# A change to a kernel

A Trainium2 kernel in raw Bass. Each change is traced through the code before it is run; then its result is given, and at the end why.

## The inputs

From the reference program:

~~~python
kernel_name = 'mk_xattn_ffn_d1_seqx_r2_d04c1f'
~~~

The reference program's inputs, by name, type and shape:

~~~text
x: float32 [8, 512, 512]
ctx_1024: float32 [8, 77, 512]
mask_BxSxS2_bk1: bool [8, 512, 77]
L0_xattn_W_merge: float32 [512, 512]
L0_xattn_b_merge: float32 [512]
L0_ffn_sim_matrix: float32 [512, 16]
L0_ffn_gates: float32 [16]
L0_ffn_q_proj: float32 [16, 512, 64]
L0_ffn_k_proj: float32 [16, 512, 64]
L0_ffn_v_proj: float32 [16, 512, 64]
L0_ffn_o_proj: float32 [16, 64, 512]
~~~

## The kernel

This version passes the check below. Parts that the changes do not touch are left out, as marked.

~~~python
from contextlib import ExitStack
import concourse.bass as bass
from concourse import mybir
ALU = mybir.AluOpType
ACT = mybir.ActivationFunctionType
AX = mybir.AxisListType
F32 = mybir.dt.float32
F32R = mybir.dt.float32r
U8 = mybir.dt.uint8
U32 = mybir.dt.uint32
P = 128
NEG_INF = -1.0e9
CAUSAL_FILL = -1.0e30
LN_EPS = 1e-5
NORM_FLOOR = 1e-12
HEAD_SCALE = 0.125
LEAD = 17
LATE_QK = 2
QK_T_AT = ({15: 0, 18: 1, 31: 2, 34: 3},
           {15: 0, 18: 1, 26: 2, 32: 3})
SCORES_AT = ({18: 0, 20: 1, 34: 2, 36: 3},
             {18: 0, 20: 1, 28: 2, 33: 3})
INVERT_AT = ({19: 0, 21: 1, 35: 2, 37: 3},
            {19: 0, 21: 1, 29: 2, 34: 3})
PROBS_T_AT = ({21: 0, 23: 1, 37: 2, 39: 3},
              {21: 0, 23: 1, 30: 2, 34: 3})
SCALE_AT = ({20: 0, 22: 1, 36: 2, 38: 3}, {20: 0, 22: 1, 30: 2, 34: 3})
GATES_T_AT = {11: 0, 29: 1}
SPREAD_SLOT = 16
SPREAD_1_SLOT = 3
LAST_SPREAD_AT = {31: (0, 1), 34: (2,), 36: (3,)}
VALUES_AT = ({25: 0, 41: 1}, {25: 0, 35: 1})
MIX_AT = ({26: (0, 0), 27: (0, 1), 28: (0, 2), 29: (0, 3),
# ... lines 34 to 36 left out
MIX_LO_AT = tuple({k + 1: job for k, job in at.items()} for at in MIX_AT)
PROJECT_AT = ({k + 2: job + ((0, 1),) for k, job in MIX_AT[0].items()},
# ... lines 39 to 41 left out
STORE_Y_AT = ({31: 0, 33: 1, 47: 2, 48: 3}, {38: 0, 39: 1, 47: 2, 48: 3})
Y_AT = ({31: 0, 32: 1, 47: 2, 48: 3},
        {38: 0, 39: 1, 41: 2, 42: 3})
GATES_1_SLOT, GATES_3_SLOT = 0, 1
ADD_AT = {0: (), 1: (0, 1), 2: (2,), 3: (3,), 4: (4,), 5: (5,), 6: (6,), 7: (7,)}
SUM_SLOT, NORM_SLOT, H_T_SLOT = 2, 4, 6
X1_HIGH_SLOT, X1_MOMENTS_SLOT, X1_SCORE_SLOT, X1_INV_SLOT, X1_LOW_SLOT = 2, 3, 4, 5, 6
SLICE_SLOT = 6
G_AT = {17: 0, 19: 1, 21: 2, 23: 3}
G_OUT_AT = 24
CENTRE_AT, CTX_T_AT = 21, {22: (0,), 23: (2,)}
X1_LEAD = 5
CTX_1_SLOT, SCORE_4_SLOT, ATT_4_SLOT = 1, 3, 4
WO_AT = {9 + 2 * n: n for n in range(8)}
WO_LOAD_AT = {5: 0, 11: 1}
RESID_SLOT = 25
class Seq:
    def __init__(self):
        self.base, self.k, self.static = 0, 0, 0
    def step(self):
        self.k += 1
        return self.base + self.k
    def now(self):
        return self.base + self.k
    def bank(self):
        return (self.static + self.k - 1) % 2
    def enter(self, turn, per):
        assert per % 2 == 0
        self.first = self.base + self.k
        self.base, self.static, self.k = self.first + per * turn, self.first, 0
    def leave(self, per, turns):
        assert self.k == per, (self.k, per)
        self.base = self.static = self.first + per * turns
        self.k = 0
def products(a, b):
    return ((a[0], b[0]), (a[0], b[1]), (a[1], b[0]))
def cross_attention_then_experts_kernel(nc, x, x_t, ctx_in, mask, merge_t, bias, sim, gates, w_qkv, w_o, out):
    B, S, D = x.shape
    C = ctx_in.shape[1]
    E = sim.shape[1]
    DH = w_qkv.shape[2] // E // 3
    TILES = S // P
    KC = D // P
    Q3 = 3 * DH
    PW = 2 * Q3
    PAIRS = E // 2
    SLOTS = TILES * PAIRS
    OC = E * DH // P
    CP = C + 1
    N_TILES = B * TILES
    W_COLS = w_qkv.shape[1] * w_qkv.shape[2]
    assert TILES == 4 and KC == 4 and PAIRS == 8 and DH == 64 and SLOTS == 32 and B == 8 and CP % 2 == 0
    x2_dram = nc.dram_tensor("x2_scratch", (B, S, D), F32, kind="Internal").ap()
    gates_dram = nc.dram_tensor("gates_scratch", (B, 2, E, 2 * P), F32, kind="Internal").ap()
    merge_dram = nc.dram_tensor("merge_scratch", (TILES, 2, P, D), F32, kind="Internal").ap()
    whole = ExitStack()
    with whole:
        def sb(name, shape, dt=F32):
            return whole.enter_context(nc.sbuf_tensor(name, shape, dt))
        def ps(name):
            return whole.enter_context(nc.psum_tensor(name, [P, 512], F32))
        def sem(name):
            return whole.enter_context(nc.semaphore(name))
        def pair(name, shape):
            return (sb(name + "_hi", shape, F32R), sb(name + "_lo", shape, F32R))
        W_CHUNK = E + W_COLS // KC
        with ExitStack() as under:
            def raw(name, shape):
                return under.enter_context(nc.sbuf_tensor(name, shape, F32))
# ... lines 111 to 116 left out
            XT = [raw(f"XT{p}", [P, D]) for p in range(2)]
# ... lines 118 to 121 left out
        V = pair("V", [P, TILES, 2, DH])
# ... lines 123 to 126 left out
        W_raw = W_raw[:].rearrange("p (c n) -> p c n", c=KC)
        Wv = [w[:].rearrange("p (c n) -> p c n", c=KC) for w in Wqkv]
        simn = [w[:, :, 0:E] for w in Wv]
        G = (sb("G_hi", [CP, D], F32R), G_lo_over)
# ... lines 131 to 135 left out
        neg_sig = sb("neg_sig", [P, E])
        neg_half = sb("neg_half", [P, TILES])
        eps = sb("eps", [P, 1])
        ctxT = sb("ctxT", [P, KC, 2, CP], F32R)
        MASK = sb("MASK", [P, X1_LEAD, C], U8)
        limit = [sb(f"limit{p}", [P, C]) for p in range(2)]
        sc = [sb(f"sc{p}", [P, C]) for p in range(2)]
# ... lines 143 to 148 left out
        x1_scale = [sb(f"x1_scale{p}", [P, 1]) for p in range(2)]
# ... lines 150 to 154 left out
        H = sb("H", [P, D])
        hT = [(sb(f"hT{p}_hi", [P, D], F32R), hT_lo_over[p]) for p in range(2)]
# ... lines 157 to 167 left out
        RW = sb("RW", [P, TILES, E])
# ... lines 169 to 189 left out
        xt_first = [XT[0][:], XT[1][:], probs[0][:], probs[1][:], spare_wo[:, 4, :]]
        x1_parts = [hT[n % 2] for n in range(TILES)] + [[part[:, 0:D] for part in probsT_all]]
# ... lines 192 to 194 left out
        sim_f = scratch[0][:, 0:KC * E].rearrange("p (c e) -> p c e", c=KC)
        sim_sq = scratch[0][:, KC * E:2 * KC * E].rearrange("p (c e) -> p c e", c=KC)
        sim_ss, sim_rn, gate_e, half_e = [scratch[0][:, (2 * KC + n) * E:(2 * KC + n + 1) * E] for n in range(4)]
        ones_f, causal_f = scratch[1][:, 0:P], scratch[1][:, P:2 * P]
        psQ = [ps(f"psQ{k}") for k in range(4)]
        psT = [ps(f"psT{k}") for k in range(2)]
        psM = ps("psM")
# ... lines 202 to 204 left out
        ld_xt = [sem(f"ld_xt{n}") for n in range(X1_LEAD)]
# ... lines 206 to 215 left out
        sim_squared, sim_summed, sim_floored = sem("sim_squared"), sem("sim_summed"), sem("sim_floored")
        sim_rooted, sim_normed, sim_hi = sem("sim_rooted"), sem("sim_normed"), sem("sim_hi")
        sim_lo = sem("sim_lo")
        w_hi, w_lo = sem("w_hi"), sem("w_lo")
# ... lines 220 to 223 left out
        x1_var_ready, x1_scale_ready = sem("x1_var_ready"), sem("x1_scale_ready")
        limit_ready = sem("limit_ready")
# ... lines 226 to 234 left out
        pow_done, norm_done = sem("pow_done"), sem("norm_done")
        h_ready = sem("h_ready")
        moved, moved_hi, moved_lo = sem("moved"), sem("moved_hi"), sem("moved_lo")
# ... lines 238 to 249 left out
        own_done = sem("own_done")
        MOVES, HIS, OWN_STEPS = 24, 14, 4 * (3 + 5) + 4
        LOOP = B - 4
        PLACED = 32
        def bodies(eng, body, seqs):
            body(0, True, False)
            body(1, True, True)
            with eng.Fori(0, LOOP) as n:
                for s, per in seqs:
                    s.enter(n, per)
                body(n + 2, True, True)
                for s, per in seqs:
                    s.leave(per, LOOP)
            body(B - 2, True, True)
            body(B - 1, True, True)
            body(B, False, True)
        def is_first(b):
            return isinstance(b, int) and b == 0
        def live(n, limit_n):
            return not isinstance(n, int) or n < limit_n
        def job_lists(k, b, qkv, lead):
            j, g = divmod(k, PAIRS)
            prepare = qkv and live(TILES * b + j + 1, N_TILES)
            cross = qkv and live(TILES * b + j + X1_LEAD, N_TILES)
            own = k >= LEAD
            return j, g, prepare, cross, (qkv if own else lead), (b if own else b - 1)
        def first_col(g):
            return E if g == 0 else 0
        def last_batch(ab):
            return isinstance(ab, int) and ab == B - 1
        def job(places, k, b):
            own = k >= LEAD
            at = places[last_batch(b if own else b - 1)]
            return at.get(k if own else SLOTS + k)
        def tile_copies(k, b, qkv, lead):
            late = k <= LATE_QK
            if not (lead if late else qkv):
                return None
            return QK_T_AT[last_batch(b - 1 if late else b)].get(SLOTS + k if late else k)
        def bank_jobs(k, b, qkv, lead):
            j, g, prepare, cross, attn, ab = job_lists(k, b, qkv, lead)
            return (["probs"] * (attn and job(PROBS_T_AT, k, b) is not None)
                    + ["ctx"] * (2 * (is_first(b) and k == CTX_1_SLOT))
                    + ["score"] * (is_first(b) and k == SCORE_4_SLOT)
                    + ["sum"] * (prepare and g == SUM_SLOT)
                    + ["score"] * (cross and g == X1_SCORE_SLOT)
                    + ["h"] * (prepare and g == H_T_SLOT)
                    + ["qk"] * (tile_copies(k, b, qkv, lead) is not None)
                    + ["gates"] * (qkv and k in GATES_T_AT)
                    + ["ctx"] * (qkv and k in CTX_T_AT and live(b + 2, B)))
        def score_bank(i, ab):
            return psQ[0] if i == 3 and last_batch(ab) else psM
        def value_bank(h, ab):
            return psQ[1] if h == 1 and last_batch(ab) else psM
        def project_banks(h, ab):
            return (psQ[2], psQ[3]) if h == 1 and last_batch(ab) else (psO, psM)
        def place(i):
            return slice((1 - i % 2) * P, (2 - i % 2) * P)
        def keys_of(half, i):
            blocks = 2 * (i - i % 2) + 3
            return half.rearrange("p (s l) -> p s l", l=P)[:, 1 - i % 2:blocks:2, :]
        def v_twice(i):
            return nat[i % 2][:, 4 * DH:5 * DH].unsqueeze(1).broadcast_to([P, 2, DH])
        def w_cols(g):
            return slice(E + g * PW, E + (g + 1) * PW)
        def ctx_bank(bank):
            return bank[:, 0:2 * CP].rearrange("p (c k) -> p c k", c=2)[:, :, 0:C]
        def row(dram, t):
            return dram.rearrange("b (t p) d -> (b t) p d", p=P)[bass.ds(t, 1)].rearrange("a p d -> p (a d)")
        def turned(t):
            return x_t.rearrange("(t p) d -> t p d", p=P)[bass.ds(t, 1)].rearrange("a p d -> p (a d)")
        with nc.Block() as block:
# ... lines 322 to 335 left out
                def load_w(g):
                    sp.dma_start(W_raw[:, :, w_cols(g)], w_qkv[:, :, g * PW:(g + 1) * PW]).then_inc(ld_w[g], 16)
                def load_slice(b, j):
                    rows = ctx_in[bass.ds(b, 1), :, j * P:(j + 1) * P].rearrange("a c d -> c (a d)")
                    sp.dma_start(cs_raw[0:C, :], rows).then_inc(cs_in, 16)
                def keep_x2(t):
                    sp.wait_ge(stats_ready, t + 1)
                    sp.dma_start(row(x2_dram, t), X2[:]).then_inc(st_x2, 16)
                def load_x2(t):
                    sp.wait_ge(st_x2, 16 * t)
                    sp.wait_ge(h_ready, t)
                    sp.dma_start(X2[:], row(x, t)).then_inc(x2_in, 16)
                def load_x1(t1, q, h_moved):
                    sp.wait_ge(moved, h_moved)
                    sp.dma_start(H[:], row(x, t1)).then_inc(x1_in, 16)
                    sp.dma_start(MASK[:, q, :], row(mask, t1)).then_inc(x1_in, 16)
                def load_xt(t, p):
                    if isinstance(t, int) and t == 0:
                        sp.wait_ge(x1_max_ready, TILES)
                    else:
                        sp.wait_ge(qkv_summed, PAIRS * t)
                    sp.dma_start(XT[p][:], turned(t + X1_LEAD)).then_inc(xt_in, 16)
                def load_merge(n, q):
                    sp.wait_ge(G_part, TILES + n)
                    for part in range(2):
                        sp.dma_start(merge[part][:].bitcast(F32), merge_dram[q, part]).then_inc(merge_in, 16)
                def store_gates(b, h, gates_moved):
                    gate = gates_dram[bass.ds(b, 1), h].rearrange("a e l -> (a e) l")
                    sp.wait_ge(moved_lo, gates_moved)
                    sp.dma_start(gate, gatesT[:]).then_inc(st_gates, 16)
                def load_spread(b, h):
                    gate = gates_dram[bass.ds(b, 1), h].rearrange("a e l -> (a e) l")
                    half = 2 * b + h
                    parts = [gate[part:part + E - 1:2, :].partition_broadcast(DH) for part in range(2)]
                    if not is_first(b) or h:
                        sp.wait_ge(mix_lo, 4 * half)
                    sp.wait_ge(st_gates, 16 * half + 16)
                    for part in range(2):
                        sp.dma_start(spread[part * DH:(part + 1) * DH, :, :], parts[part]).then_inc(spread_in, 16)
                def load_last_spread(u):
                    sp.wait_ge(mix_lo, 8 * (B - 1) + u + 1)
                    sp.wait_ge(st_gates, 32 * B)
                    for part in range(2):
                        first_row = 4 * u + part
                        gate = gates_dram[B - 1, 1, first_row:first_row + 3:2, :].partition_broadcast(DH)
                        sp.dma_start(spread[part * DH:(part + 1) * DH, 2 * u:2 * u + 2, :], gate).then_inc(last_in[u], 16)
                def load_resid(b, i):
                    if not is_first(b) or i >= 2:
                        sp.wait_ge(y_out[i % 2], 16 * (2 * b + i // 2))
                    sp.dma_start(resid[i % 2][:], row(x2_dram, TILES * b + i)).then_inc(res_in[i % 2], 16)
                def store_y(b, i):
                    sp.wait_ge(y_ready, TILES * b + i + 1)
                    sp.dma_start(row(out, TILES * b + i), resid[i % 2][:]).then_inc(y_out[i % 2], 16)
# ... lines 389 to 413 left out
                def body(b, qkv, lead):
                    for k in range(SLOTS):
                        j, g, prepare, cross, attn, ab = job_lists(k, b, qkv, lead)
                        t = TILES * b + j
                        if cross and g == 0 and not (is_first(b) and j == 0):
                            load_xt(t, (j + 1) % 2)
                        for work in bank_jobs(k, b, qkv, lead):
                            n = moves.step()
                            if work == "gates":
                                gates_moved = n
                            if work == "h" and cross and live(t + X1_LEAD + 1, N_TILES):
                                load_x1(t + X1_LEAD + 1, (j + 2) % TILES, n)
                        if prepare and g == SUM_SLOT + 1:
                            keep_x2(t + 1)
                            if live(t + 2, N_TILES):
                                load_slice(b + (j + 2) // TILES, (j + 2) % TILES)
                            if j == 2 and live(b + 2, B):
                                sp.dma_start(ctx_raw[0:C, :], ctx_in[bass.ds(b + 2, 1)].rearrange(
                                    "b c d -> (b c) d")).then_inc(ctx_raw_in, 16)
                        if prepare and g == NORM_SLOT + 1 and live(t + 2, N_TILES):
                            load_x2(t + 2)
                        if is_first(b) and qkv and k in WO_LOAD_AT:
                            h = WO_LOAD_AT[k]
                            sp.dma_start(Wo_raw[:, h * OC // 2:(h + 1) * OC // 2, :],
                                         w_o[:, h * OC // 2:(h + 1) * OC // 2, :]).then_inc(ld_wo[h], 16)
                        if is_first(b) and qkv and k == 9:
                            sp.wait_ge(st_merge, 32 * TILES)
                            load_merge(0, 0)
                        if qkv and k - 1 in GATES_T_AT:
                            store_gates(b, GATES_T_AT[k - 1], gates_moved)
                        if qkv and k in G_AT:
                            n = TILES * b + G_AT[k] + 1
                            if live(n, N_TILES - TILES):
                                load_merge(n, (G_AT[k] + 1) % TILES)
                        if qkv and k == SPREAD_SLOT:
                            load_spread(b, 0)
                        if lead and qkv and k == SPREAD_1_SLOT:
                            load_spread(b - 1, 1)
                        if attn and last_batch(ab):
                            for u in LAST_SPREAD_AT.get(k if qkv else SLOTS + k, ()):
                                load_last_spread(u)
                        if attn and job(STORE_Y_AT, k, b) is not None:
                            store_y(ab, job(STORE_Y_AT, k, b))
                        if lead and k == (5 if qkv else 8):
                            load_resid(b - 1, 2)
                            load_resid(b - 1, 3)
                        if qkv and k == RESID_SLOT:
                            load_resid(b, 0)
                            load_resid(b, 1)
# ... lines 463 to 466 left out
            def _(pool):
# ... lines 468 to 475 left out
                def limits(t1, q, p):
                    pool.drain()
                    pool.tensor_scalar(room[:], MASK[:, q, :], -1.0, -3.0e38, ALU.add, ALU.mult)
                    pool.drain()
                    pool.tensor_scalar(limit[p][:], room[:], NEG_INF, None, ALU.add).then_inc(limit_ready, 1)
                def x1_power(t1, p):
                    pool.wait_ge(x1_var_ready, t1 + 1)
                    pool.tensor_tensor(x1_scale[p][:], x1_var[p][:], neg_half[:, 0:1], ALU.pow
                                       ).then_inc(x1_scale_ready, 1)
# ... lines 485 to 500 left out
                for n in range(TILES):
# ... lines 502 to 512 left out
                    if n == 1:
                        pool.wait_ge(ld_sim, 16)
                        pool.tensor_tensor(sim_sq, sim_f, sim_f, ALU.mult).then_inc(sim_squared, 1)
                        pool.wait_ge(bias_made, 1)
                        pool.tensor_tensor(bias_lo, bias_f, bias_hi.bitcast(F32), ALU.subtract).then_inc(bias_made, 1)
                pool.wait_ge(sim_floored, 1)
                pool.tensor_tensor(sim_rn, sim_ss, half_e, ALU.pow).then_inc(sim_rooted, 1)
# ... lines 520 to 524 left out
                def body(b, qkv, lead):
                    for k in range(SLOTS):
                        j, g, prepare, cross, attn, ab = job_lists(k, b, qkv, lead)
                        t = TILES * b + j
                        t1, p1 = t + X1_LEAD, (j + 1) % 2
                        if prepare and g == SUM_SLOT:
                            powers(t + 1, (j + 1) % 2)
                        if cross and g == X1_MOMENTS_SLOT:
                            pool.wait_ge(x1_in, 32 * (t1 - X1_LEAD + 1))
                            pool.wait_ge(x1_max_ready, t1 - 1)
                            x1_power(t1, p1)
                            limits(t1, (j + 1) % TILES, p1)
                bodies(pool, body, [])
            @block.scalar
            def _(act):
                moves = Seq()
                def centre(src, dump, n):
                    act.activation(dump, src, ACT.Copy, scale=-1.0 / D, accum_out=ctx_mean[:, 0:1]).then_inc(ctx_dumped, 1)
                    act.wait_ge(ctx_dumped, n + 1)
                    act.activation(src, src, ACT.Identity, bias=ctx_mean[:, 0:1]).then_inc(centred, 1)
                def copy_ctx(chunks=(0, 2)):
                    for c in chunks:
                        act.wait_ge(moved, moves.step())
                        act.activation(ctxT[:, c:c + 2, 0, 0:C], ctx_bank(psT[moves.bank()]), ACT.Copy
                                       ).then_inc(moved_hi, 1)
                def copy_rows(p):
                    act.wait_ge(moved, moves.step())
                    act.activation(hT[p][0][:], psT[moves.bank()][:], ACT.Copy).then_inc(moved_hi, 1)
                def turned_high(t1, p):
                    if isinstance(t1, int) and t1 < X1_LEAD:
                        act.wait_ge(ld_xt[t1], 16)
                        src = xt_first[t1]
                    else:
                        act.wait_ge(xt_in, 16 * (t1 - X1_LEAD + 1))
                        src = XT[p][:]
                    high = x1_parts[t1][0] if isinstance(t1, int) and t1 < X1_LEAD else hT[p][0]
                    act.activation(high[:, 0:D], src, ACT.Copy).then_inc(xt_hi, 1)
                def x1_exp(t1, p):
                    act.wait_ge(x1_max_ready, t1 + 1)
                    act.activation(sc[p][:], sc[p][:], ACT.Exp, bias=x1_max[p][:, 0:1], accum_out=x1_sum[p][:]
                                   ).then_inc(x1_exp_done, 1)
                def x1_high(t1, q, p, batch):
                    act.wait_ge(x1_inv_ready, t1 + 1)
                    if q == 0 and not is_first(batch):
                        act.wait_ge(G_part, TILES * batch)
                    act.activation(att[0][:, q, 0:C], sc[p][:], ACT.Copy, scale=x1_inv[p][:, 0:1]).then_inc(att_hi, 1)
                def slice_high(t):
                    act.wait_ge(cs_in, 16 * (t + 1))
                    act.activation(cs[0][0:C, :], cs_raw[0:C, :], ACT.Copy).then_inc(cs_hi, 1)
                def w_high(g):
                    act.wait_ge(ld_w[g], 16)
                    act.activation(Wv[0][:, :, w_cols(g)], W_raw[:, :, w_cols(g)], ACT.Copy).then_inc(w_hi, 1)
                def merge_high(n):
                    act.wait_ge(ld_merge[n], 16)
                    act.activation(merge_first[0][n], merge_raw[:, n, :], ACT.Copy).then_inc(merge_hi, 1)
                def G_high(n):
                    act.wait_ge(G_part, TILES * (n + 1))
                    act.activation(G[0][0:C, :], psO[0:C, :], ACT.Copy).then_inc(G_hi, 1)
                for n in range(TILES):
                    act.dma_start(xt_first[n], turned(n)).then_inc(ld_xt[n], 16)
                act.wait_ge(ld_ctx[0], 16)
                centre(ctx_first[0], centre_dump, 0)
                act.wait_ge(dve_init, 1)
                copy_ctx()
                turned_high(0, 0)
                turned_high(1, 1)
                act.wait_ge(ld_bias, 16)
                act.activation(bias_hi, bias_f, ACT.Copy).then_inc(bias_made, 1)
                moves.step()
                x1_exp(0, 0)
                turned_high(2, 0)
                x1_high(0, 0, 0, 0)
# ... lines 597 to 602 left out
                act.wait_ge(ld_gates, 16)
                act.activation(gate_e, gate_e, ACT.Exp, scale=-1.0).then_inc(gate_e_made, 1)
                moves.step()
                x1_exp(2, 0)
                merge_high(2)
                x1_high(2, 2, 0, 0)
                merge_high(3)
                w_high(0)
                moves.step()
                x1_exp(3, 1)
                x1_high(3, 3, 1, 0)
                slice_high(0)
                turned_high(TILES, 0)
                act.wait_ge(sim_normed, 1)
                act.activation(simn[0], sim_f, ACT.Copy).then_inc(sim_hi, 1)
                G_high(0)
                moves.step()
                w_high(1)
                act.wait_ge(ld_ctx[1], 16)
                centre(ctx_first[1], centre_dump, 1)
                w_high(2)
                copy_rows(0)
                slice_high(1)
                w_high(3)
                def body(b, qkv, lead):
# ... lines 628 to 719 left out
            def _(dve):
                own, moves, his = Seq(), Seq(), Seq()
                def link(ins):
                    ins.then_inc(own_done, 1)
                    dve.wait_ge(own_done, own.step())
                def lo(dst, cols, dst_hi, view=None):
                    moves.step()
                    bank = psT[moves.bank()]
                    src = bank[:, cols] if view is None else view(bank)
                    dve.wait_ge(moved_hi, his.step())
                    dve.tensor_tensor(dst, src, dst_hi.bitcast(F32), ALU.subtract).then_inc(moved_lo, 1)
                def low_rows(p):
                    lo(hT[p][1][:], slice(0, D), hT[p][0][:])
                def turned_low(t1, p):
                    dve.wait_ge(xt_hi, t1 + 1)
                    src = xt_first[t1] if isinstance(t1, int) and t1 < X1_LEAD else XT[p][:]
                    high, low = x1_parts[t1] if isinstance(t1, int) and t1 < X1_LEAD else hT[p]
                    dve.tensor_tensor(low[:, 0:D], src, high[:, 0:D].bitcast(F32), ALU.subtract).then_inc(xt_lo, 1)
                def low_ctx(chunks=(0, 2)):
                    for c in chunks:
                        lo(ctxT[:, c:c + 2, 1, 0:C], None, ctxT[:, c:c + 2, 0, 0:C], ctx_bank)
                def x1_moments(t1, p, tile):
                    dve.bn_stats(x1_stats[:], tile)
                    dve.drain()
                    dve.bn_aggr(x1_mv[:], x1_stats[:])
                    dve.drain()
                    if not isinstance(t1, int) or t1 >= 2:
                        dve.wait_ge(x1_scale_ready, t1 - 1)
                    dve.tensor_scalar(x1_var[p][:], x1_mv[:, 1:2], LN_EPS, float(D), ALU.add, ALU.mult
                                      ).then_inc(x1_var_ready, 1)
                def x1_limit(t1, p):
                    dve.wait_ge(moved, moves.step())
                    bank = psT[moves.bank()]
                    if isinstance(t1, int) and t1 < X1_LEAD:
                        dve.wait_ge(x1_scale_ready, t1 + 1)
                        dve.wait_ge(limit_ready, t1 + 1)
                        dve.scalar_tensor_tensor(out=sc[p][:], in0=bank[:, 0:C], scalar=x1_scale[p][:, 0:1],
                                                 in1=limit[p][:], op0=ALU.mult, op1=ALU.min).then_inc(moved_lo, 1)
                    else:
                        dve.tensor_copy(sc[p][:], bank[:, CP:CP + C])
                        dve.drain()
                        dve.tensor_tensor(sc[p][:], bank[:, 0:C], sc[p][:], ALU.add).then_inc(moved_lo, 1)
                        dve.drain()
                        dve.wait_ge(x1_scale_ready, t1 + 1)
                        dve.wait_ge(limit_ready, t1 + 1)
                        dve.scalar_tensor_tensor(out=sc[p][:], in0=sc[p][:], scalar=x1_scale[p][:, 0:1],
                                                 in1=limit[p][:], op0=ALU.mult, op1=ALU.min)
                    dve.drain()
                    dve.tensor_reduce(x1_max[p][:], sc[p][:], AX.X, ALU.max, negate=True).then_inc(x1_max_ready, 1)
                def x1_invert(t1, p):
                    dve.wait_ge(x1_exp_done, t1 + 1)
                    dve.reciprocal(x1_inv[p][:], x1_sum[p][:]).then_inc(x1_inv_ready, 1)
                def x1_low(t1, q, p):
                    dve.wait_ge(att_hi, t1 + 1)
                    dve.scalar_tensor_tensor(out=att[1][:, q, 0:C], in0=sc[p][:], scalar=x1_inv[p][:, 0:1],
                                             in1=att[0][:, q, 0:C].bitcast(F32), op0=ALU.mult, op1=ALU.subtract
                                             ).then_inc(att_lo, 1)
                def slice_low(t):
                    dve.wait_ge(cs_hi, t + 1)
                    dve.tensor_tensor(cs[1][0:C, :], cs_raw[0:C, :], cs[0][0:C, :].bitcast(F32), ALU.subtract
                                      ).then_inc(cs_lo, 1)
                def w_low(g):
                    dve.wait_ge(w_hi, g + 1)
                    cols = w_cols(g)
                    dve.tensor_tensor(Wv[1][:, :, cols], W_raw[:, :, cols], Wv[0][:, :, cols].bitcast(F32), ALU.subtract
                                      ).then_inc(w_lo, 1)
                def merge_low(n):
                    dve.wait_ge(merge_hi, n + 1)
                    dve.tensor_tensor(merge_first[1][n], merge_raw[:, n, :], merge_first[0][n].bitcast(F32), ALU.subtract
                                      ).then_inc(merge_lo, 1)
                def G_low(n):
                    dve.wait_ge(G_hi, n + 1)
                    dve.tensor_tensor(G[1][0:C, :], psO[0:C, :], G[0][0:C, :].bitcast(F32), ALU.subtract).then_inc(G_lo, 1)
                def add_x2(t):
                    n = moves.step()
                    dve.wait_ge(moved, n)
                    if t is not None:
                        dve.wait_ge(x2_in, 16 * t)
                    dve.tensor_tensor(X2[:], psT[moves.bank()][:], X2[:], ALU.add).then_inc(moved_lo, 1)
                    return n
                def row_stats(n):
                    dve.wait_ge(moved_lo, n)
                    dve.bn_stats(stats[:], X2[:])
                    dve.drain()
                    dve.bn_aggr(mv[:], stats[:]).then_inc(stats_ready, 1)
                def normalise(t, p):
                    dve.wait_ge(pow_done, t + 1)
                    dve.tensor_scalar(H[:], X2[:], mv[:, 0:1], pow_out[p][:, 0:1], ALU.subtract, ALU.mult
                                      ).then_inc(h_ready, 1)
                def read_logits(t, p):
                    dve.wait_ge(norm_done, t + 1)
                    dve.scalar_tensor_tensor(out=logit[:], in0=psQ[0][:, 0:E], scalar=pow_out[p][:, 1:2],
                                             in1=neg_sig[:], op0=ALU.mult, op1=ALU.add)
                    dve.drain()
                def gates_1(t):
                    link(dve.max(top[:], logit[:]))
                    dve.tensor_scalar(gate_bias[:], top[:, 0:1], -1.0, 0.0, ALU.mult, ALU.min).then_inc(gate_in_ready, 1)
                    dve.max_index(top_at[:], top[:], logit[:])
                    link(dve.tensor_scalar(none_open[:], top[:, 0:1], 0.0, -1.0, ALU.is_le, ALU.mult))
                    link(dve.tensor_scalar(spare[:], top_at[:, 0:2], -float(E), none_open[:, 0:1], ALU.add, ALU.mult))
                def gates_3(t, j):
                    dve.wait_ge(gate_exp_ready, t + 1)
                    link(dve.scalar_tensor_tensor(out=weight[:], in0=logit[:], scalar=0.0, in1=gate_exp[:],
                                                  op0=ALU.is_gt, op1=ALU.mult))
                    for n in range(2):
                        link(dve.scalar_tensor_tensor(out=weight[:], in0=rev[:], scalar=spare[:, n:n + 1], in1=weight[:],
                                                      op0=ALU.is_equal, op1=ALU.add))
                    link(dve.tensor_reduce(gate_sum[:], weight[:], AX.X, ALU.add))
                    link(dve.reciprocal(gate_inv[:], gate_sum[:]))
                    dve.tensor_scalar(RW[:, j, :], weight[:], gate_inv[:, 0:1], None, ALU.mult).then_inc(rw_ready, 1)
                def add_experts(b, j, g):
                    n = SLOTS * b + PAIRS * j + g
# ... lines 832 to 834 left out
                    for e in range(2):
                        src = psQ[g % 4][:, first_col(g) + e * Q3:first_col(g) + (e + 1) * Q3]
                        w = RW[:, j, 2 * g + e:2 * g + e + 1]
                        if g == 0:
                            dve.tensor_scalar(acc[e][:], src, w, None, ALU.mult).then_inc(expert_added, 1)
                        else:
                            dve.wait_ge(expert_added, 2 * n + e - 1)
                            dve.scalar_tensor_tensor(out=acc[e][:], in0=src, scalar=w, in1=acc[e][:],
                                                     op0=ALU.mult, op1=ALU.add).then_inc(expert_added, 1)
                dve.memset(ctxT[:].bitcast(F32), 0.0)
                for part in range(2):
# ... lines 846 to 864 left out
                x1_moments(3, 1, x_first[3])
                x1_invert(1, 1)
                turned_low(3, 1)
                x1_low(1, 1, 1)
                x1_limit(2, 0)
                merge_low(0)
                x1_invert(2, 0)
                merge_low(1)
                x1_low(2, 2, 0)
                dve.wait_ge(sim_summed, 1)
                dve.tensor_scalar(sim_ss, psM[:, 0:E], NORM_FLOOR ** 2, None, ALU.max).then_inc(sim_floored, 1)
                x1_limit(3, 1)
                merge_low(2)
                x1_invert(3, 1)
                merge_low(3)
                x1_low(3, 3, 1)
                slice_low(0)
                dve.wait_ge(ld_x[TILES], 32)
                x1_moments(TILES, 0, x_first[TILES])
                turned_low(TILES, 0)
                dve.wait_ge(sim_rooted, 1)
                for c in range(KC):
                    last = dve.tensor_tensor(sim_f[:, c, :], sim_f[:, c, :], sim_rn, ALU.mult)
                last.then_inc(sim_normed, 1)
                G_low(0)
                dve.wait_ge(gate_e_made, 1)
                link(dve.tensor_scalar(gate_e, gate_e, 1.0, None, ALU.add))
                link(dve.reciprocal(gate_e, gate_e))
                dve.tensor_scalar(neg_sig[:], gate_e, -1.0, None, ALU.mult)
                dve.wait_ge(sim_hi, 1)
                dve.tensor_tensor(simn[1], sim_f, simn[0].bitcast(F32), ALU.subtract).then_inc(sim_lo, 1)
                x2_moved = add_x2(None)
                row_stats(x2_moved)
                w_low(0)
                normalise(0, 0)
                w_low(1)
                low_rows(0)
                w_low(2)
                slice_low(1)
                w_low(3)
                def body(b, qkv, lead):
                    for k in range(SLOTS):
                        j, g, prepare, cross, attn, ab = job_lists(k, b, qkv, lead)
                        t = TILES * b + j
                        tp = j % 2
                        t1, p1, q1 = t + X1_LEAD, (j + 1) % 2, (j + 1) % TILES
                        if qkv and is_first(b) and k + 4 < PAIRS:
# ... lines 912 to 930 left out
                        if qkv and g == PAIRS - 1:
# ... lines 932 to 934 left out
                            dve.tensor_tensor(nat[tp][:, 0:4 * DH].rearrange("p (a r d) -> p a r d", a=2, r=2),
                                              qk_of[0], qk_of[1], ALU.add).then_inc(nat_ready, 1)
                            dve.tensor_tensor(nat[tp][:, 4 * DH:5 * DH], acc[0][:, 2 * DH:Q3], acc[1][:, 2 * DH:Q3],
                                              ALU.add).then_inc(nat_ready, 1)
                        if qkv and is_first(b) and k in WO_AT:
                            n = WO_AT[k]
                            dve.wait_ge(wo_hi, n + 1)
                            dve.tensor_tensor(Wo[1][:, n, :], Wo_raw[:, n, :], Wo[0][:, n, :].bitcast(F32),
                                              ALU.subtract).then_inc(wo_lo, 1)
                        if attn and job(Y_AT, k, b) is not None:
                            i = job(Y_AT, k, b)
# ... lines 946 to 977 left out
                        if n is not None:
# ... lines 979 to 987 left out
                            dve.tensor_tensor(V[1][:, n, :, :], v_twice(n), V[0][:, n, :, :].bitcast(F32),
                                              ALU.subtract).then_inc(v_lo, 1)
                        if qkv and k in GATES_T_AT:
                            n = 2 * b + GATES_T_AT[k]
                            dve.wait_ge(moved, moves.step())
                            if not is_first(b) or GATES_T_AT[k]:
                                dve.wait_ge(st_gates, 16 * n)
                            dve.tensor_copy(gatesT[:], psT[moves.bank()][0:E, 0:2 * P]).then_inc(moved_lo, 1)
                        if qkv and k in CTX_T_AT and live(b + 2, B):
                            low_ctx(CTX_T_AT[k])
# ... lines 998 to 1030 left out
            def _(pe):
                moves, his = Seq(), Seq()
                def next_bank(ready, value, has_high=True):
                    n = moves.step()
                    if has_high:
                        his.step()
                    if not isinstance(n, int) or n >= 3:
                        pe.wait_ge(moved_lo, n - 2)
                    pe.wait_ge(ready, value)
                    return psT[moves.bank()]
                def move_rows(tile, ready, value):
                    bank = next_bank(ready, value)
                    for c in range(KC):
                        last = pe.transpose(bank[:, c * P:(c + 1) * P], tile[:, c * P:(c + 1) * P], ident[:])
                    last.then_inc(moved, 1)
                def move_ctx(tile, n, chunks=(0, 2)):
                    for c in chunks:
                        bank = ctx_bank(next_bank(centred, n + 1))
                        for s in range(2):
                            last = pe.transpose(bank[:, s, :], tile[:, (c + s) * P:(c + s + 1) * P], ident[0:C, 0:C])
                        last.then_inc(moved, 1)
                def x1_score(t1, p):
                    bank = next_bank(xt_lo, t1 + 1, has_high=False)
                    apart = isinstance(t1, int) and t1 < X1_LEAD
                    for c in range(KC):
                        high, low = [part[:, c * P:(c + 1) * P] for part in (x1_parts[t1] if apart else hT[p])]
                        if apart:
                            for n, (a, w) in enumerate(products((high, low), (ctxT[:, c, 0, :], ctxT[:, c, 1, :]))):
                                last = pe.matmul(bank[:, 0:CP], a, w, start=(c == 0 and n == 0),
                                                 stop=(c == KC - 1 and n == 2))
                            continue
                        pe.matmul(bank[:, 0:2 * CP], high, ctxT[:, c, :, :].rearrange("p a k -> p (a k)"),
                                  start=(c == 0), stop=False, skip_group_check=True)
                        last = pe.matmul(bank[:, 0:CP], low, ctxT[:, c, 0, :], start=False, stop=(c == KC - 1),
                                         skip_group_check=True)
                    last.then_inc(moved, 1)
                def sum_G(q, chunk):
                    for n, (a, w) in enumerate(products(att, chunk)):
                        last = pe.matmul(psO[0:CP, :], a[:, q, :], w, start=(q == 0 and n == 0),
                                         stop=(q == TILES - 1 and n == 2))
                    last.then_inc(G_part, 1)
                def sum_x2(t, b):
                    pe.wait_ge(G_lo, b + 1)
                    bank = next_bank(cs_lo, t + 1, has_high=False)
                    for n, (a, w) in enumerate(products(cs, G)):
                        last = pe.matmul(bank[:], a[:], w[:], start=(n == 0), stop=(n == 2))
                    last.then_inc(moved, 1)
                pe.wait_ge(pool_init, 2)
                move_ctx(ctx_first[0], 0)
                for n in range(TILES):
                    x1_score(n, n % 2)
                    if n == 2:
                        pe.wait_ge(sim_squared, 1)
                        for c in range(KC):
                            last = pe.matmul(psM[:, 0:E], ones_f, sim_sq[:, c, :], start=(c == 0), stop=(c == KC - 1))
                        last.then_inc(sim_summed, 1)
                for q in range(TILES):
                    pe.wait_ge(merge_lo, q + 1)
                    pe.wait_ge(att_lo, q + 1)
                    sum_G(q, [part[q] for part in merge_first])
                pe.wait_ge(bias_placed, PLACED)
                sum_x2(0, 0)
                move_rows(H, h_ready, 1)
                since_h, since_qk = [0], [0]
                def body(b, qkv, lead):
                    qk_moved = {2: moves.now() - since_qk[0]}
                    probs_moved = {}
                    for k in range(SLOTS):
# ... lines 1099 to 1101 left out
                        if qkv:
                            n = SLOTS * b + k
                            if k == 0:
                                pe.wait_ge(moved_lo, moves.now() - since_h[0])
                            elif g == 0:
                                pe.wait_ge(moved_lo, h_moved)
                            if is_first(b) and k == 0:
                                pe.wait_ge(sim_lo, 1)
                            if is_first(b) and k < PAIRS:
                                pe.wait_ge(w_lo, k + 1)
                            if not isinstance(b, int) or n >= 4:
                                pe.wait_ge(expert_added, 2 * (n - 3))
                            for c in range(KC):
                                for m, (a, w) in enumerate(products(hT[tp], Wv)):
                                    last = pe.matmul(psQ[g % 4][:, 0:first_col(g) + PW], a[:, c * P:(c + 1) * P],
                                                     w[:, c, E + g * PW - first_col(g):E + (g + 1) * PW],
                                                     start=(c == 0 and m == 0), stop=(c == KC - 1 and m == 2))
                            last.then_inc(qkv_summed, 1)
                        if attn and job(PROBS_T_AT, k, b) is not None:
                            i = job(PROBS_T_AT, k, b)
                            bank = next_bank(probs_scaled, TILES * ab + i + 1)
                            for s in range(i + 1):
                                last = pe.transpose(bank[:, s * P:(s + 1) * P], probs[i % 2][:, s * P:(s + 1) * P],
                                                    ident[:])
                            last.then_inc(moved, 1)
                            probs_moved[i] = moves.now()
                        if qkv and is_first(b) and k == CTX_1_SLOT:
# ... lines 1129 to 1139 left out
                        if i is not None:
                            bank = next_bank(nat_ready, 2 * (TILES * (b - 1 if k <= LATE_QK else b) + i + 1))
                            for s in range(2):
                                last = pe.transpose(bank[:, s * P:(s + 1) * P], nat[i % 2][:, s * P:(s + 1) * P],
                                                    ident[:])
                            last.then_inc(moved, 1)
                            qk_moved[i], qk_count = moves.now(), moves.k
                        if qkv and k in GATES_T_AT:
                            h = GATES_T_AT[k]
                            bank = next_bank(rw_ready, TILES * b + 2 * h + 2, has_high=False)
                            for s in range(2):
                                last = pe.transpose(bank[0:E, place(s)], RW[:, 2 * h + s, :], ident[:])
                            last.then_inc(moved, 1)
                        if qkv and k in CTX_T_AT and live(b + 2, B):
                            move_ctx(ctx_raw[0:C, :], b + 2, CTX_T_AT[k])
# ... lines 1155 to 1224 left out
_OUTS = [((8, 512, 512), 'float32')]
def kernel(x, ctx_1024, mask_BxSxS2_bk1, L0_xattn_W_merge, L0_xattn_b_merge, L0_ffn_sim_matrix, L0_ffn_gates,
# ... lines 1227 to 1231 left out
    E, D, DH = L0_ffn_q_proj.shape
    def rows_on_partitions(w):
        return w.reshape(-1, 128, w.shape[-1]).transpose(1, 0, 2)
# ... lines 1235 to 1250 left out
    for name, a in laid.items():
        a = _np.ascontiguousarray(a)
        arrays[f"in_{name}"] = a
        args.append(nc.dram_tensor(f"in_{name}", a.shape, _mybir.dt.from_np(a.dtype), kind="ExternalInput").ap())
    for i, (shape, dtype) in enumerate(_OUTS):
        dt = _mybir.dt.from_np(_np.dtype(dtype))
        args.append(nc.dram_tensor(f"out_{i}", shape, dt, kind="ExternalOutput").ap())
# ... lines 1258 to 1261 left out
~~~

## The check

Each version is built for the chip and then run in the instruction-level simulator with its race detector on. The run must end, and the outputs must be finite and agree with the reference within bounds. A version can fail by a data race, a semaphore race, a deadlock, NaN or inf, wrong values, a read of memory that it has not written, or a refusal by the build. The simulator fills memory that was never written with NaN and refuses most reads of bytes that still belong to an earlier tile. The race detector takes semaphore waits and drains, with what follows from them, as order. Queue order serves between TensorE's matmuls and transposes, except in the row-tile case below; on another engine it does not order a compute instruction's write after an earlier compute instruction's read, whatever the distance. It also counts as data races, when nothing orders them, two engines on one PSUM bank and 32-partition quadrant, reads included; two matmuls from different row tiles of one tiling mode into one bank and quadrant; and two Pool instructions in which different Q7 cores both read or both write the same 16 partitions, the cores being counted from each operand's start partition. A wait on an engine's compute instruction covers its earlier compute instructions. Most reads of SBUF or PSUM bytes last written under another tensor's name are refused, padding included.

## Change 1, to the kernel above

~~~diff
--- before.py
+++ after.py
@@ -580,10 +580,11 @@
                 def G_high(n):
                     act.wait_ge(G_part, TILES * (n + 1))
                     act.activation(G[0][0:C, :], psO[0:C, :], ACT.Copy).then_inc(G_hi, 1)
-                for n in range(TILES):
-                    act.dma_start(xt_first[n], turned(n)).then_inc(ld_xt[n], 16)
+                act.dma_start(xt_first[0], turned(0)).then_inc(ld_xt[0], 16)
                 act.wait_ge(ld_ctx[0], 16)
                 centre(ctx_first[0], centre_dump, 0)
+                for n in range(1, TILES):
+                    act.dma_start(xt_first[n], turned(n)).then_inc(ld_xt[n], 16)
                 act.wait_ge(dve_init, 1)
                 copy_ctx()
                 turned_high(0, 0)
@@ -613,9 +614,9 @@
                 x1_high(3, 3, 1, 0)
                 slice_high(0)
                 turned_high(TILES, 0)
+                G_high(0)
                 act.wait_ge(sim_normed, 1)
                 act.activation(simn[0], sim_f, ACT.Copy).then_inc(sim_hi, 1)
-                G_high(0)
                 moves.step()
                 w_high(1)
                 act.wait_ge(ld_ctx[1], 16)
@@ -750,20 +751,14 @@
                 def x1_limit(t1, p):
                     dve.wait_ge(moved, moves.step())
                     bank = psT[moves.bank()]
-                    if isinstance(t1, int) and t1 < X1_LEAD:
-                        dve.wait_ge(x1_scale_ready, t1 + 1)
-                        dve.wait_ge(limit_ready, t1 + 1)
-                        dve.scalar_tensor_tensor(out=sc[p][:], in0=bank[:, 0:C], scalar=x1_scale[p][:, 0:1],
-                                                 in1=limit[p][:], op0=ALU.mult, op1=ALU.min).then_inc(moved_lo, 1)
-                    else:
-                        dve.tensor_copy(sc[p][:], bank[:, CP:CP + C])
-                        dve.drain()
-                        dve.tensor_tensor(sc[p][:], bank[:, 0:C], sc[p][:], ALU.add).then_inc(moved_lo, 1)
-                        dve.drain()
-                        dve.wait_ge(x1_scale_ready, t1 + 1)
-                        dve.wait_ge(limit_ready, t1 + 1)
-                        dve.scalar_tensor_tensor(out=sc[p][:], in0=sc[p][:], scalar=x1_scale[p][:, 0:1],
-                                                 in1=limit[p][:], op0=ALU.mult, op1=ALU.min)
+                    dve.tensor_copy(sc[p][:], bank[:, CP:CP + C])
+                    dve.drain()
+                    dve.tensor_tensor(sc[p][:], bank[:, 0:C], sc[p][:], ALU.add).then_inc(moved_lo, 1)
+                    dve.drain()
+                    dve.wait_ge(x1_scale_ready, t1 + 1)
+                    dve.wait_ge(limit_ready, t1 + 1)
+                    dve.scalar_tensor_tensor(out=sc[p][:], in0=sc[p][:], scalar=x1_scale[p][:, 0:1],
+                                             in1=limit[p][:], op0=ALU.mult, op1=ALU.min)
                     dve.drain()
                     dve.tensor_reduce(x1_max[p][:], sc[p][:], AX.X, ALU.max, negate=True).then_inc(x1_max_ready, 1)
                 def x1_invert(t1, p):
@@ -778,11 +773,14 @@
                     dve.wait_ge(cs_hi, t + 1)
                     dve.tensor_tensor(cs[1][0:C, :], cs_raw[0:C, :], cs[0][0:C, :].bitcast(F32), ALU.subtract
                                       ).then_inc(cs_lo, 1)
-                def w_low(g):
+                def w_low(g, half=None):
                     dve.wait_ge(w_hi, g + 1)
                     cols = w_cols(g)
-                    dve.tensor_tensor(Wv[1][:, :, cols], W_raw[:, :, cols], Wv[0][:, :, cols].bitcast(F32), ALU.subtract
-                                      ).then_inc(w_lo, 1)
+                    chunks = slice(0, KC) if half is None else slice(half * KC // 2, (half + 1) * KC // 2)
+                    last = dve.tensor_tensor(Wv[1][:, chunks, cols], W_raw[:, chunks, cols],
+                                             Wv[0][:, chunks, cols].bitcast(F32), ALU.subtract)
+                    if half != 0:
+                        last.then_inc(w_lo, 1)
                 def merge_low(n):
                     dve.wait_ge(merge_hi, n + 1)
                     dve.tensor_tensor(merge_first[1][n], merge_raw[:, n, :], merge_first[0][n].bitcast(F32), ALU.subtract
@@ -871,9 +869,9 @@
                 x1_invert(2, 0)
                 merge_low(1)
                 x1_low(2, 2, 0)
+                x1_limit(3, 1)
                 dve.wait_ge(sim_summed, 1)
                 dve.tensor_scalar(sim_ss, psM[:, 0:E], NORM_FLOOR ** 2, None, ALU.max).then_inc(sim_floored, 1)
-                x1_limit(3, 1)
                 merge_low(2)
                 x1_invert(3, 1)
                 merge_low(3)
@@ -882,24 +880,25 @@
                 dve.wait_ge(ld_x[TILES], 32)
                 x1_moments(TILES, 0, x_first[TILES])
                 turned_low(TILES, 0)
+                G_low(0)
+                w_low(0, 0)
+                x2_moved = add_x2(None)
+                row_stats(x2_moved)
                 dve.wait_ge(sim_rooted, 1)
                 for c in range(KC):
                     last = dve.tensor_tensor(sim_f[:, c, :], sim_f[:, c, :], sim_rn, ALU.mult)
                 last.then_inc(sim_normed, 1)
-                G_low(0)
+                w_low(0, 1)
+                normalise(0, 0)
+                dve.wait_ge(sim_hi, 1)
+                dve.tensor_tensor(simn[1], sim_f, simn[0].bitcast(F32), ALU.subtract).then_inc(sim_lo, 1)
+                w_low(1)
+                low_rows(0)
+                w_low(2)
                 dve.wait_ge(gate_e_made, 1)
                 link(dve.tensor_scalar(gate_e, gate_e, 1.0, None, ALU.add))
                 link(dve.reciprocal(gate_e, gate_e))
                 dve.tensor_scalar(neg_sig[:], gate_e, -1.0, None, ALU.mult)
-                dve.wait_ge(sim_hi, 1)
-                dve.tensor_tensor(simn[1], sim_f, simn[0].bitcast(F32), ALU.subtract).then_inc(sim_lo, 1)
-                x2_moved = add_x2(None)
-                row_stats(x2_moved)
-                w_low(0)
-                normalise(0, 0)
-                w_low(1)
-                low_rows(0)
-                w_low(2)
                 slice_low(1)
                 w_low(3)
                 def body(b, qkv, lead):
@@ -1051,14 +1050,9 @@
                         last.then_inc(moved, 1)
                 def x1_score(t1, p):
                     bank = next_bank(xt_lo, t1 + 1, has_high=False)
-                    apart = isinstance(t1, int) and t1 < X1_LEAD
                     for c in range(KC):
-                        high, low = [part[:, c * P:(c + 1) * P] for part in (x1_parts[t1] if apart else hT[p])]
-                        if apart:
-                            for n, (a, w) in enumerate(products((high, low), (ctxT[:, c, 0, :], ctxT[:, c, 1, :]))):
-                                last = pe.matmul(bank[:, 0:CP], a, w, start=(c == 0 and n == 0),
-                                                 stop=(c == KC - 1 and n == 2))
-                            continue
+                        parts = x1_parts[t1] if isinstance(t1, int) and t1 < X1_LEAD else hT[p]
+                        high, low = [part[:, c * P:(c + 1) * P] for part in parts]
                         pe.matmul(bank[:, 0:2 * CP], high, ctxT[:, c, :, :].rearrange("p a k -> p (a k)"),
                                   start=(c == 0), stop=False, skip_group_check=True)
                         last = pe.matmul(bank[:, 0:CP], low, ctxT[:, c, 0, :], start=False, stop=(c == KC - 1),
@@ -1079,11 +1073,10 @@
                 move_ctx(ctx_first[0], 0)
                 for n in range(TILES):
                     x1_score(n, n % 2)
-                    if n == 2:
-                        pe.wait_ge(sim_squared, 1)
-                        for c in range(KC):
-                            last = pe.matmul(psM[:, 0:E], ones_f, sim_sq[:, c, :], start=(c == 0), stop=(c == KC - 1))
-                        last.then_inc(sim_summed, 1)
+                pe.wait_ge(sim_squared, 1)
+                for c in range(KC):
+                    last = pe.matmul(psM[:, 0:E], ones_f, sim_sq[:, c, :], start=(c == 0), stop=(c == KC - 1))
+                last.then_inc(sim_summed, 1)
                 for q in range(TILES):
                     pe.wait_ge(merge_lo, q + 1)
                     pe.wait_ge(att_lo, q + 1)
~~~

### Trace

1. Hunks in order.
 - ACT prologue: `xt_first[1..3]` DMAs are issued after `centre(ctx_first[0], ...)`; semaphores `ld_xt[n]`.
 - ACT: `G_high(0)` goes ahead of the `sim_normed` wait; psO, `G_part`, `G_hi`.
 - `x1_limit`: the branch for t1 < 5 is removed; `sc[p]`, psT columns CP:CP+C.
 - `w_low`: optional half; `w_lo`.
 - DVE prologue: `x1_limit(3, 1)` precedes the `sim_summed` wait; G_low, half of w_low(0), add_x2 and row_stats precede `sim_rooted`; the gate_e/`neg_sig` chain goes after w_low(2).
 - PE: `x1_score` always uses the 2*CP form; the sim_sq sum into psM follows all four scores.

2. ACT DMAs. The first act.wait is on `ld_ctx[0]`, which an ACT load of xt does not feed. `centre` waits on its own `ctx_dumped`. `turned_high(1, 1)` waits `ld_xt[1]` >= 16, and its DMA is issued above it. The old order let these DMAs run beside centre, so centre's buffers were already disjoint. Nothing is lost.

3. Score matmuls. For c=0, `high` times both ctxT halves writes 0:2*CP with start=True, which clears the bank's bits. Then `low` times the high half adds into 0:CP. Through c=3, columns 0:C hold hi·hi + lo·hi, and CP:CP+C hold hi·lo. The old form summed the same three products. Is the padding column of ctxT written? `dve.memset(ctxT[:]...)` covers it before ACT's copies, and the old slices `ctxT[:, c, 0, :]` and `ctxT[:, c, 1, :]` included it. Tile 4, scored at slot 3 of batch 0, takes the same form and x1_limit reads it the same way. Writer and reader changed together.

4. `x1_limit` now writes `sc[p]` before the `x1_scale_ready` and `limit_ready` waits. Does that write overtake an earlier read of sc[p]? For t=3, p=1, the DVE reader is x1_low(1,1,1), printed before x1_limit(2,0), which holds several drains. ACT's x1_high(1) read is behind `att_hi` >= 2, awaited in x1_low(1). For t=2, p=0, x1_low(0) lies in left-out lines; x1_moments(3) has drains and x1_invert(1) waits `x1_exp_done` >= 2, which follows `x1_max_ready` 2 on DVE. If x1_low(0) keeps the printed alternation, it lies before these. For t=4, x1_limit(3)'s drains stand after x1_low(2). Inside the function each sc write and read has a drain between. Closed as far as printed.

5. The two-operand rule: `tensor_tensor(sc, bank, sc)` has one PSUM input and one SBUF input, which is legal. `moved_lo` rides on this add, after the earlier tensor_copy from the same bank, so releasing the bank covers both reads. Moves stay numbered: ctx 1 and 2, scores 3 to 6, x2 7, rows 8. Score 3 (n=6) waits `moved_lo` >= 4, which is x1_limit(1).

6. Possible cycle around sim. PE: score 3, then `sim_squared`, sum, `sim_summed`. DVE: x1_limit(3) needs score 3 only, then `sim_summed`, then `sim_floored`. Pool raises limits for tiles 0 to 3 in its loop (partly left out) and waits `sim_floored` only after that loop. x1_limit(3) needs `x1_scale_ready` and `limit_ready` at 4, both from the loop. Pool does not need sim_floored first. No cycle.

7. Possible cycle around G. ACT: turned_high(4), G_high(0) waits `G_part` 4. PE's sum_G needs `merge_lo` 4 and `att_lo` 4, both raised on DVE before slice_low(0). ACT's merge_high(3), x1_high(3) precede G_high. DVE's G_low waits `G_hi` 1; ACT reaches it without `sim_normed`. add_x2 waits move 7: PE needs `G_lo` 1, `cs_lo` 1, `bias_placed` and `moved_lo` 5, all available earlier. Had G_high stayed behind the `sim_normed` wait, ACT and DVE would block each other; the matching move avoids that.

8. After row_stats, DVE waits `sim_rooted`, which Pool gives after `sim_floored`. Then `sim_normed`, w_low(0,1), normalise(0) with `pow_done` 1 after `stats_ready` 1. The `sim_hi` wait needs ACT's simn copy, which needs `sim_normed`, already raised. w_low(1) needs w_high(1), next on ACT. low_rows(0) needs copy_rows, after w_high(2). PE's move_rows needs `h_ready` 1. All advance.

9. Halved w_low(0). KC=4: chunks 0:2, then 2:4. Half 0 raises nothing, half 1 raises `w_lo` to 1, so PE's `w_lo` >= 1 at k=0 covers both, since a wait on an engine's compute instruction covers its earlier compute instructions. For w_low(0,0), moved earlier, the `G_hi` wait already covers PE's reads of merge and att parts. Columns start at E, apart from simn.

10. psM: written by PE after score 3, read by DVE after `sim_summed`. sum_G uses psO, so there is no shared bank with that read. psO: ACT reads after `G_part`, DVE after `G_hi`.

11. The gate chain. `neg_sig` is now written after w_low(2). Its first reader is read_logits(0) on DVE, whose call is left out; GATES_1_SLOT = 0 suggests slot 0. Before, PE's `w_lo` >= 1 wait covered neg_sig's write, so a `qkv_summed` wait on DVE closed it. Now `w_lo` 1 comes before neg_sig. Is it a stale read? Behind the write stand slice_low(1) and the large w_low(3), and by the printed condition `k + 4 < PAIRS` presumably more work at slot 0. The Trainium skill, in its VectorE page, reports that a read after a write with no semaphore goes stale between consecutive ops and that one intervening DVE op removes it. The check's queue-order statement denies a write after an earlier read, and this is the opposite direction. Whether a wait or drain lies between is in left-out lines. This stays the thinnest place.

12. gate_e itself: Exp on ACT, `gate_e_made` awaited, then two link steps, each with its `own_done` value; the ops moved between them use no link, so own's count is unchanged. gate_e is 16 columns of scratch[0], disjoint from sim_f, sim_sq and sim_rn, so sim writes leave it intact. Which later tensor reuses scratch[0] is not printed; its first writer must now follow a slightly later read.

13. simn[1] reads sim_f after `sim_hi`, which follows `sim_normed`; in-place sim_f writes are covered. `sim_lo` is still raised before body, and PE waits it at k=0.

14. Weighing: no cycle, no count shift, same products. The riskiest access is read_logits' read of the late `neg_sig`; slice_low(1) and w_low(3) between, with `norm_done` and slot-0 waits, make it likely sound. Next is the early sc write, closed by the drains of the preceding x1_limit. The forecast is a pass, with a race on neg_sig as the main alternative.

Verdict before the run: it passes the check (chance of passing: 73 in 100).

### Result

The version failed with a data race.

~~~text
RaceCondition: Single-core race (core 0)
READ(neg_sig) without proper synchronization with prior op WRITE(neg_sig) which is DVE instruction #75, but this READ is only synchronized with DVE instructions through #74.
Prior Instruction I-2158 : DVE TensorScalarPtr wait:S[own_done]>=2 out=[dt.float32@neg_sig_set:[[16, 128], [1, 16]]] in=[dt.float32@spread_set+160:[[2048, 128], [1, 16]], -1] op0=AluOpType.mult reverse0=False op1=AluOpType.bypass reverse1=False apply_transpose=False is_tensor_scalar_addr=False is_scalar_tensor_tensor=False is_tensor_tensor_scan=False negate_second_output=False 
Current Instruction I-2167 : DVE TensorScalarPtr wait:S[norm_done]>=1 out=[dt.float32@logit_set:[[16, 128], [1, 16]]] in=[dt.float32@psQ0_set:[[512, 128], [1, 16]], dt.float32@pow_out0_set+1:[[2, 128], [1, 1]], dt.float32@neg_sig_set:[[16, 128], [1, 16]]] op0=AluOpType.mult reverse0=False op1=AluOpType.add reverse1=False apply_transpose=False is_tensor_scalar_addr=False is_scalar_tensor_tensor=True is_tensor_tensor_scan=False negate_second_output=False 
~~~

## Trying a fix

Step 11 found this access. DVE #75 is the moved `neg_sig` write; its `own_done>=2` covers the reciprocal, #74, where the reader's cover ends. The reader's `norm_done>=1` does not reach #75. A completion order is needed; a drain beside the write gives it without changing counts.

~~~diff
--- before.py
+++ after.py
@@ -900,4 +900,5 @@
                 link(dve.reciprocal(gate_e, gate_e))
                 dve.tensor_scalar(neg_sig[:], gate_e, -1.0, None, ALU.mult)
+                dve.drain()
                 slice_low(1)
                 w_low(3)
~~~

The drain completes the `neg_sig` write before `slice_low(1)`, `w_low(3)` and every `read_logits`, so the reported pair is ordered. It waits on earlier DVE instructions only, so it can close no cycle between engines, and it changes no semaphore count or space. The remaining risk is a second race in the reordered prologue or in left-out slot code that this stop hid; the printed waits make that unlikely. Chance of passing: 87 in 100.

The patched version passed the check.

The pass confirms that the drain orders the `neg_sig` write before its reader; the patched version was not run on a chip. It removes the reported race by a completion order and keeps the new order of the prologue. A drain after `w_low(3)`, before `def body`, would also order the pair.

## Why change 1 failed

By the check's text, waits and drains order two DVE instructions, and queue order does not. Before the change, `row_stats` came after the write: its `moved_lo` wait on the later `add_x2` and its drain covered it.

On a chip, likely only the checker objects: the Trainium skill's VectorE page measured that one intervening DVE op removes the stale read, and `slice_low(1)` and `w_low(3)` stand between. This pair was not run on a chip.

The trace in hindsight. Step 11 reached the right pair and then let it go. It said "this is the opposite direction", treating a rule about write after read as leave for read after write. Yet the check takes "semaphore waits and drains" as order. It also used the chip measurement about an intervening op to answer a question about the checker.

Step 14's "with `norm_done` and slot-0 waits, make it likely sound" is false. `stats_ready`, which can lead to `norm_done`, and `h_ready` are raised by `row_stats` and `normalise(0, 0)`, printed above the moved write.

Step 11 also named only `w_lo` as the old protection. It missed the nearer one in `row_stats`. Listing every increment and drain after the new position, and asking which of them covers the write for the reader, would have shown no cover in the printed lines. The call of `read_logits` and part of the slot code are left out, so only the message settles that no cover stands there either. The counts in steps 5 and 7 hold.

To carry over. When a write on an engine other than TensorE is moved later past a wait or drain that covered it, list the waits and drains that now stand between it and its reader. Between DVE instructions, intervening ops may be enough on the chip, but this check wants a wait or drain that covers the write.
